# A change to a kernel

A Trainium2 kernel in Tile. Each change is traced through the code before it is run; then its result is given, and at the end why.

## The inputs

From the reference program:

~~~python
kernel_name = 'mk_xattn_ffn_d1_seqx_r4_db1f3e'
~~~

The reference program's inputs, by name, type and shape:

~~~text
x: float32 [32, 112, 512]
ctx_2048: float32 [32, 375, 512]
L0_xattn_q_w: float32 [512, 512]
L0_xattn_q_b: float32 [512]
L0_xattn_k_w: float32 [512, 512]
L0_xattn_k_b: float32 [512]
L0_xattn_v_w: float32 [512, 512]
L0_xattn_v_b: float32 [512]
L0_xattn_k_img_w: float32 [512, 512]
L0_xattn_k_img_b: float32 [512]
L0_xattn_v_img_w: float32 [512, 512]
L0_xattn_v_img_b: float32 [512]
L0_xattn_o_w: float32 [512, 512]
L0_xattn_o_b: float32 [512]
L0_xattn_norm_q_w: float32 [512]
L0_xattn_norm_k_w: float32 [512]
L0_xattn_norm_k_img_w: float32 [512]
L0_ffn_w_router: float32 [512]
L0_ffn_wq: float32 [512, 2048]
L0_ffn_bq: float32 [2048]
L0_ffn_wk: float32 [512, 1024]
L0_ffn_bk: float32 [1024]
L0_ffn_wv: float32 [512, 1024]
L0_ffn_bv: float32 [1024]
L0_ffn_wo: float32 [2048, 512]
L0_ffn_w_gate: float32 [512, 2048]
L0_ffn_w_up: float32 [512, 2048]
L0_ffn_w_down: float32 [2048, 512]
L0_ffn_ln1_w: float32 [512]
L0_ffn_ln2_w: float32 [512]
~~~

## The kernel

This version passes the check below.

~~~python
import math
from contextlib import ExitStack
import concourse.bass as bass
import concourse.tile as tile
from concourse import mybir
from concourse._compat import with_exitstack
from concourse.masks import make_identity
F32 = mybir.dt.float32
F16 = mybir.dt.float16
U32 = mybir.dt.uint32
AF = mybir.ActivationFunctionType
ALU = mybir.AluOpType
AX = mybir.AxisListType
PSUM = bass.MemoryType.PSUM
DRAM = bass.MemoryType.DRAM
D = 512
KC = 4
NH = 16
HD = 32
L = 112
IMG = 257
NT = 118
CAP = 14
WS = 64.0
FS = 32.0
ISQ = 1.0 / math.sqrt(128.0)
PASSES = ((0, 0), (0, 1), (1, 0))
SOON = 144
HALVES = ("msFssFsFmFsmsmFwFwF", "sFFssmwFsFsFsFmFFFwmmFF")
FORD = "KcKQQKOOtoKVVKqVKbVaVV"
T_RU = 3
T_RB = 2
T_FW = 12
T_PE = 3
T_PT = 3
T_PB = 3
T_COS = "VGV"
T_A = "Q01W2"
T_LQ = 3
T_LS = 1
T_LV = -1
T_H3 = 9
class Stream:
    def __init__(self, todo=()):
        self.todo = list(todo)
    def step(self):
        while self.todo:
            try:
                next(self.todo[0])
                return
            except StopIteration:
                self.todo.pop(0)
    def drain(self):
        while self.todo:
            self.step()
def once(f, *args):
    f(*args)
    yield
def also(f, *args):
    f(*args)
    return
    yield
def part(gen):
    if gen:
        next(gen, None)
    yield
@with_exitstack
def whole(ctx, tc, a, NB, out):
    nc = tc.nc
    V, S, G, T = nc.vector, nc.scalar, nc.gpsimd, nc.tensor
    NG = NB // 8
    R = 8 * CAP
    TT = R * NG
    def pool(stack, name, bufs, side=None, space=None):
        kw = {"side": side} if side else {}
        if space:
            kw["space"] = space
        return stack.enter_context(tc.tile_pool(name=name, bufs=bufs, **kw))
    p_k = pool(ctx, "pk", 2, space=PSUM)
    p_o = pool(ctx, "po", 1, space=PSUM)
    dr = pool(ctx, "dr", 1, space=DRAM)
    base = pool(ctx, "base", 1)
    sm = pool(ctx, "sm", 4)
    cL = pool(ctx, "cL", 1)
    wL = pool(ctx, "wL", 2)
    one = ExitStack()
    p_m = pool(one, "pm", 1, space=PSUM)
    p_s = pool(one, "ps", 2, space=PSUM)
    p_a = pool(one, "pa", 1, space=PSUM)
    cp = pool(one, "cl", 1)
    wk = pool(one, "wl", 2)
    two = ExitStack()
    cr = pool(two, "cr", 1, side="right")
    wr_ = pool(two, "wr", 2, side="right")
    mhalf = base.tile([128, 1], F32, name="mhalf")
    G.memset(mhalf, -0.5)
    scores = [base.tile([L, 8], F32, name=f"scores{t}") for t in range(NG)]
    x1d = [dr.tile([L * 8, D], F32, name=f"x1d{t}") for t in range(NG)]
    def raw_tile(p):
        return p.tile([128, D], F32, name="craw", bufs=3)
    def split(dst, src, scale):
        S.activation(dst[0], src, AF.Copy, scale=scale)
        V.scalar_tensor_tensor(dst[1], src, scale, dst[0], ALU.mult, ALU.subtract)
    def load_weight(p, name):
        w2 = p.tile([128, 2, KC, D], F16, name=f"w_{name}")
        for kc in range(KC):
            raw = raw_tile(wr_)
            nc.sync.dma_start(raw, a[name][:, kc])
            split((w2[:, 0, kc], w2[:, 1, kc]), raw, WS)
        return w2
    def bcast(p, name, P, n=D):
        t = p.tile([P, n], F32, name=f"bc_{name}")
        nc.sync.dma_start(t, a[name].broadcast_to([P, n]))
        return t
    def matmul3_steps(ps, hi, lo, w2):
        for kc in range(KC):
            if kc == 2:
                yield
            T.matmul(ps, lhsT=hi[:, kc], rhs=w2[:, 0, kc], start=(kc == 0), stop=False)
            T.matmul(ps, lhsT=hi[:, kc], rhs=w2[:, 1, kc], start=False, stop=False)
            T.matmul(ps, lhsT=lo[:, kc], rhs=w2[:, 0, kc], start=False, stop=(kc == KC - 1))
    def matmul3(*args):
        for _ in matmul3_steps(*args):
            pass
    def kbank():
        return p_k.tile([128, D], F32, name="pk")
    def obank():
        return p_o.tile([128, D], F32, name="po")
    def soon():
        return tc.high_priority(offset=SOON)
    ksI = [cr.tile([128, NH, 128], F16, name=f"ksI{i}") for i in range(2)]
    ksT = cr.tile([128, NH, 128], F16, name="ksT")
    for t in ksI + [ksT]:
        G.memset(t[:, :, 96:128], 0.0)
    for t in ksI:
        G.memset(t[:, :, 96:97], 1.0)
    G.memset(ksT[:, :, 97:98], 1.0)
    kTs = [(cr if i == 2 else cp).tile([128, NH, 384], F16, name=f"kT{i}") for i in range(3)]
    qsP = [cp.tile([L, NH, 128], F16, name=f"qs{i}") for i in range(2)]
    vI = [cp.tile([128, 2, NH, 33], F16, name=f"vI{i}") for i in range(4)]
    vT = [cp.tile([128, 2, NH, 2, 33], F16, name=f"vT{i}") for i in range(2)]
    PW = 4 * L + 16
    pP = [cp.tile([128, 3, 2, PW], F16, name=f"P{i}") for i in range(2)]
    def fill_constants():
        for t in qsP:
            G.memset(t[:, :, 96:128], 0.0)
        for t in vI:
            G.memset(t[:, 0, :, 32:33], 1.0)
            G.memset(t[:, 1, :, 32:33], 0.0)
        for t in vT:
            G.memset(t, 0.0)
            G.memset(t[:, 0, :, 1, 32:33], 1.0)
        for t in pP:
            G.memset(t[:, :, :, 4 * L :], 0.0)
    KCOLS = (0, 32, 64)
    QCOLS = (0, 64, 32)
    def rms_stack(ps, n, bias, w, dst, cols):
        ch, cl, cd = (dst[:n, :, c : c + HD] for c in cols)
        t = wr_.tile([128, NH, HD], F32, name="nrm", bufs=2)[:n]
        tf = t.rearrange("p a b -> p (a b)")
        with soon():
            V.tensor_tensor(tf, ps[:n], bias[:n], ALU.add)
        ss = sm.tile([128, 1], F32, name="ss")
        S.activation(cd, t, AF.Square, accum_out=ss[:n])
        r = sm.tile([128, 1], F32, name="rinv")[:n]
        G.tensor_scalar(r, ss[:n], 1.0 / D, 1e-6 * WS * WS, ALU.mult, ALU.add)
        G.tensor_tensor(r, r, mhalf[:n], ALU.pow)
        if w is None:
            S.activation(ch, t, AF.Copy, scale=r)
            V.scalar_tensor_tensor(cl, t, r, ch, ALU.mult, ALU.subtract)
        else:
            V.scalar_tensor_tensor(tf, tf, r, w[:n], ALU.mult, ALU.mult)
            S.copy(ch, t)
            G.tensor_tensor(cl, t, ch, ALU.subtract)
        V.tensor_copy(cd, ch)
    state = {b: {} for b in range(NB)}
    def load_chunk(b, c):
        craw = raw_tile(wr_)
        nc.sync.dma_start(craw, a["ctxt"][b, c].rearrange("p k n -> p (k n)"))
        chl = wr_.tile([128, 2, KC, 128], F16, name="chl", bufs=4)
        S.copy(chl[:, 0].rearrange("p k n -> p (k n)"), craw)
        V.tensor_tensor(chl[:, 1].rearrange("p k n -> p (k n)"), craw, chl[:, 0].rearrange("p k n -> p (k n)"), ALU.subtract)
        state[b][f"c{c}"] = chl
    def keys(b):
        kT = kTs[b % 3]
        for c in (1, 2, 0):
            chl = state[b][f"c{c}"]
            pk = kbank()
            yield from matmul3_steps(pk, chl[:, 0], chl[:, 1], wki if c else wkt)
            if c == 0:
                ks = ksT
                rms_stack(pk, NT, bkt, nkt, ks, KCOLS)
                nc.sync.dma_start(ks[NT:128].rearrange("p a b -> p (a b)"), lkd[b : b + 1].broadcast_to([10, NH * 128]))
            else:
                ks = ksI[c - 1]
                rms_stack(pk, 128, bki, nki, ks, KCOLS)
            nc.sync.dma_start_transpose(kT[:, :, 128 * c : 128 * c + 128], ks.rearrange("p a b -> p (a b)"))
            yield
    def batch_values(b):
        return [vT[b % 2], vI[2 * (b % 2)], vI[2 * (b % 2) + 1]]
    def values(b):
        for c in (1, 2, 0):
            vt = batch_values(b)[c]
            chl = state[b].pop(f"c{c}")
            pv = kbank()
            yield from matmul3_steps(pv, chl[:, 0], chl[:, 1], wvi if c else wvt)
            if c == 0:
                n, vh, vl = NT, vt[:NT, 0, :, 1, 0:32], vt[:NT, 1, :, 1, 0:32]
                nc.sync.dma_start(vt[NT : NT + 1].rearrange("p u a i b -> p (u a i b)"), lvd[b : b + 1])
            else:
                n, vh, vl = 128, vt[:, 0, :, 0:32], vt[:, 1, :, 0:32]
            pvv = pv[:n].rearrange("p (a b) -> p a b", a=NH)
            with soon():
                S.copy(vh, pvv)
                V.tensor_tensor(vl, pvv, vh, ALU.subtract)
            yield
    def rowpow(x, scale, eps):
        r = sm.tile([L, 1], F32, name="lnr")
        G.tensor_scalar(r, x, scale, eps, ALU.mult, ALU.add)
        G.tensor_tensor(r, r, mhalf[:L], ALU.pow)
        return r
    def layer_norm_stats(t):
        st = sm.tile([L, 6], F32, name="st")
        V.bn_stats(st, t)
        mv = sm.tile([L, 2], F32, name="mv")
        V.bn_aggr(mv, st)
        return mv[:, 0:1], rowpow(mv[:, 1:2], 1.0, 1e-5)
    def split_transpose(p, t, name, bufs):
        hl = wL.tile([L, 2, D], F16, name="hl", bufs=2)
        S.copy(hl[:, 0], t)
        G.tensor_tensor(hl[:, 1], t, hl[:, 0], ALU.subtract)
        tT = p.tile([128, 2, KC, L], F16, name=name, bufs=bufs)
        nc.sync.dma_start_transpose(tT.rearrange("p u k l -> p (u k) l"), hl.rearrange("p u d -> p (u d)"))
        return tT
    def load_queries(b):
        xt = wr_.tile([L, D], F32, name="xt", bufs=2)
        nc.sync.dma_start(xt, a["x"][b])
        m, r = layer_norm_stats(xt)
        V.tensor_scalar(xt, xt, m, r, ALU.subtract, ALU.mult)
        state[b]["xT"] = split_transpose(wr_, xt, "xT", 1)
    def queries(b):
        xT = state[b]["xT"]
        pq = kbank()
        yield from matmul3_steps(pq[:L], xT[:, 0], xT[:, 1], wq)
        qs = qsP[b % 2]
        rms_stack(pq, L, bq, None, qs, QCOLS)
        q1 = state[b]["q1"] = wk.tile([128, NH, L], F16, name="q1", bufs=2)
        nc.sync.dma_start_transpose(q1, qs.rearrange("p a b -> p (a b)"))
        yield
    def maxima(b, g):
        qs, q1, kT = qsP[b % 2], state[b]["q1"], kTs[b % 3]
        for h in range(4 * g, 4 * g + 4, 2):
            pm = p_m.tile([L, 2, 512], F32, name="pm")
            for j in range(2):
                T.matmul(pm[:, j, :384], lhsT=q1[0:96, h + j, :], rhs=kT[0:96, h + j, :], start=True, stop=True)
            V.tensor_reduce(qs[:, h : h + 2, 96:97], pm[:, :, NT:384], AX.X, ALU.max, negate=True)
            V.tensor_reduce(qs[:, h : h + 2, 97:98], pm[:, :, 0:NT], AX.X, ALU.max, negate=True)
            if h % 4 == 2:
                q2 = state[b][f"q2{g}"] = wk.tile([128, 4, L], F16, name="q2", bufs=3)
                nc.sync.dma_start_transpose(q2, qs[:, 4 * g : 4 * g + 4].rearrange("p a b -> p (a b)"))
            yield
    def score(b, g):
        kT, q2 = kTs[b % 3], state[b][f"q2{g}"]
        P = pP[(4 * b + g) % 2]
        for c in range(3):
            ps = p_s.tile([128, 512], F32, name="ps")
            for j in range(4):
                T.matmul(ps[:, L * j : L * j + L], lhsT=kT[:, 4 * g + j, 128 * c : 128 * c + 128], rhs=q2[:, j, :], start=True, stop=True)
            p32 = wk.tile([128, 4 * L], F32, name="p32", bufs=2)
            S.activation(p32, ps[:, : 4 * L], AF.Exp)
            S.activation(P[:, c, 0, : 4 * L], ps[:, : 4 * L], AF.Exp)
            e = G if (g + c) % 2 else V
            e.tensor_tensor(P[:, c, 1, : 4 * L], p32, P[:, c, 0, : 4 * L], ALU.subtract)
            yield
    def weigh(b, g):
        vs = batch_values(b)
        P = pP[(4 * b + g) % 2]
        if g == 0:
            state[b]["ao"] = wL.tile([L, NH, HD], F32, name="ao", bufs=2)
        ao = state[b]["ao"]
        pa = p_a.tile([128, 4, 2, 33], F32, name="pa")
        for j in range(4):
            h = 4 * g + j
            o = L * j
            for c in range(3):
                K = 128 if c else NT + 1
                to = pa[:, j, 0] if c else pa[:, j]
                for n, (u, w) in enumerate(PASSES):
                    T.matmul(to, lhsT=P[:K, c, w, o : o + 128], rhs=vs[c][:K, u, h], start=(j == c == n == 0), stop=(j == 3 and c == n == 2))
        rc = sm.tile([L, 4, 2, 1], F32, name="rc")
        V.reciprocal(rc, pa[:L, :, :, 32:33])
        an = wL.tile([L, 4, 2, HD], F32, name="an", bufs=1)
        V.tensor_tensor(an, pa[:L, :, :, 0:32], rc.broadcast_to([L, 4, 2, HD]), ALU.mult)
        G.tensor_tensor(ao[:, 4 * g : 4 * g + 4], an[:, :, 0], an[:, :, 1], ALU.add)
    def finish(b):
        aT = split_transpose(wL, state[b]["ao"].rearrange("p a b -> p (a b)"), "aT", 1)
        xr = wL.tile([L, D], F32, name="xr", bufs=1)
        nc.sync.dma_start(xr, a["x"][b])
        G.tensor_tensor(xr, xr, crow, ALU.add)
        yield
        po = obank()
        yield from matmul3_steps(po[:L], aT[:, 0], aT[:, 1], wo)
        x1 = xr
        V.scalar_tensor_tensor(x1, po[:L], 1.0 / (WS * WS), xr, ALU.mult, ALU.add)
        nc.sync.dma_start(x1d[b // 8][L * (b % 8) : L * (b % 8) + L], x1)
        m, r = layer_norm_stats(x1)
        hs = wL.tile([L, D], F32, name="hs", bufs=1)
        sc = sm.tile([L, 1], F32, name="sc")
        V.scalar_tensor_tensor(hs, x1, m, wr, ALU.subtract, ALU.mult, accum_out=sc)
        G.tensor_tensor(scores[b // 8][:, b % 8 : b % 8 + 1], sc, r, ALU.mult)
        ab = sm.tile([L, 2], F32, name="ab")
        V.scalar_tensor_tensor(ab[:, 1:2], m, -1.0, r, ALU.mult, ALU.mult)
        V.tensor_scalar(ab[:, 0:1], r, 1.0, 1.0, ALU.mult, ALU.add)
        S.activation(hs, x1, AF.Identity, scale=ab[:, 0:1], bias=ab[:, 1:2])
        nc.sync.dma_start(out[L * b : L * b + L], hs)
        yield
    def ok(b):
        return 0 <= b < NB
    nq = raw_tile(wr_)
    nc.sync.dma_start(nq, a["nq"].broadcast_to([128, D]))
    def key_constants(bias, norm):
        b, n = bcast(cr, bias, 128), bcast(cr, norm, 128)
        G.tensor_scalar(b, b, WS, 0.0, ALU.mult, ALU.add)
        V.scalar_tensor_tensor(n, n, 1.0 / math.sqrt(HD), nq, ALU.mult, ALU.mult)
        return b, n
    lkd = dr.tile([NB, NH * 128], F16, name="lkd")
    lvd = dr.tile([NB, 2 * NH * 66], F16, name="lvd")
    for c in (1, 2):
        load_chunk(0, c)
    wki = load_weight(cr, "kiw")
    bki, nki = key_constants("kib", "nki")
    lraw = raw_tile(wr_).rearrange("p (k n) -> p k n", k=KC)[:, :, :NB]
    nc.sync.dma_start(lraw, a["ctxl"])
    lhl = wr_.tile([128, 2, KC, 128], F16, name="chl", bufs=4)[:, :, :, :NB]
    S.copy(lhl[:, 0], lraw)
    V.tensor_tensor(lhl[:, 1], lraw, lhl[:, 0], ALU.subtract)
    load_chunk(0, 0)
    pl = kbank()
    matmul3(pl[:NB], lhl[:, 0], lhl[:, 1], wki)
    rms_stack(pl, NB, bki, nki, ksI[0], KCOLS)
    nc.sync.dma_start(lkd, ksI[0][:NB].rearrange("p a b -> p (a b)"))
    wkt = load_weight(cr, "kw")
    bkt, nkt = key_constants("kb", "nk")
    for _ in keys(0):
        pass
    load_queries(0)
    wq = load_weight(cr, "qw")
    bq = bcast(cr, "qb", L)
    G.tensor_scalar(bq, bq, WS, 0.0, ALU.mult, ALU.add)
    wvi = load_weight(cr, "viw")
    pl = kbank()
    matmul3(pl[:NB], lhl[:, 0], lhl[:, 1], wvi)
    lvs = vT[1][:NB]
    G.memset(lvs, 0.0)
    G.memset(lvs[:, 0, :, 0, 32:33], 1.0)
    plv = pl[:NB].rearrange("p (a b) -> p a b", a=NH)
    S.copy(lvs[:, 0, :, 0, 0:32], plv)
    V.tensor_tensor(lvs[:, 1, :, 0, 0:32], plv, lvs[:, 0, :, 0, 0:32], ALU.subtract)
    nc.sync.dma_start(lvd, lvs.rearrange("p u a i b -> p (u a i b)"))
    fill_constants()
    for _ in queries(0):
        pass
    wvt = load_weight(cr, "vw")
    for _ in values(0):
        pass
    if NB > 1:
        load_queries(1)
        load_chunk(1, 1)
        load_chunk(1, 2)
    wo = load_weight(cL, "ow")
    wr = bcast(base, "wr", 128)
    bvc = sm.tile([128, 2, KC], F32, name="bvc", bufs=1)
    nc.sync.dma_start(bvc, a["bvcol"])
    bvs = sm.tile([128, KC], F32, name="bvs", bufs=1)
    V.tensor_tensor(bvs, bvc[:, 0], bvc[:, 1], ALU.add)
    V.tensor_scalar_mul(bvs, bvs, WS)
    bvh = sm.tile([128, 2, KC], F16, name="bvh", bufs=1)
    V.tensor_copy(bvh[:, 0], bvs)
    V.tensor_tensor(bvh[:, 1], bvs, bvh[:, 0], ALU.subtract)
    crow = bcast(cL, "ob", L)
    bvx = wL.tile([128, 2, KC, L], F16, name="aT", bufs=1)
    V.tensor_copy(bvx, bvh.unsqueeze(3).broadcast_to([128, 2, KC, L]))
    pc = kbank()
    matmul3(pc[:L], bvx[:, 0], bvx[:, 1], wo)
    V.scalar_tensor_tensor(crow, pc[:L], 1.0 / (WS * WS), crow, ALU.mult, ALU.add)
    wr = wr[:L]
    FH, FKV, I = 16, 8, 2048
    E = {}
    rows, sel, gate, seld = {}, {}, {}, {}
    kF, vF, PT = {}, {}, {}
    ident = base.tile([128, 128], F32, name="ident")
    make_identity(nc, ident)
    boff = base.tile([8, 1], F32, name="boff")
    nc.sync.dma_start(boff, a["f_boff"])
    hT = base.tile([128, 2, KC, TT], F16, name="hT")
    def rms_split_T(x, hl, dst, t):
        ss = sm.tile([R, 1], F32, name="fss")
        S.activation(hl[:, 0], x, AF.Square, accum_out=ss)
        r = rowpow(ss, 1.0 / D, 1e-6)
        S.activation(hl[:, 0], x, AF.Copy, scale=r)
        V.scalar_tensor_tensor(hl[:, 1], x, r, hl[:, 0], ALU.mult, ALU.subtract)
        nc.sync.dma_start_transpose(dst.rearrange("p u k l -> p (u k) l")[:, :, R * t : R * t + R], hl.rearrange("p u d -> p (u d)"))
    def gather_x1(dst, t):
        G.indirect_dma_start(out=dst, out_offset=None, in_=x1d[t], in_offset=bass.IndirectOffsetOnAxis(ap=rows[t][:, 1:2], axis=0))
    def pick(t):
        pt = obank()
        T.transpose(pt[:8, :L], scores[t], ident[:L, :L])
        sc = base.tile([8, L], F32, name="sct")
        V.tensor_copy(sc, pt[:8, :L])
        idx = base.tile([8, 16], U32, name="idx")
        m8 = base.tile([8, 16], F32, name="m8")
        V.max(m8[:, 0:8], sc)
        V.max_index(idx[:, 0:8], m8[:, 0:8], sc)
        V.match_replace(sc, m8[:, 0:8], sc, -3.0e38)
        V.max(m8[:, 8:16], sc)
        V.max_index(idx[:, 8:16], m8[:, 8:16], sc)
        neg = base.tile([8, 16], F32, name="neg")
        V.memset(neg, -1.0e6)
        V.tensor_scalar(neg[:, :CAP], idx[:, :CAP], -1.0, 0.0, ALU.mult, ALU.add)
        srt = base.tile([8, 16], F32, name="srt")
        V.max(srt[:, 0:8], neg)
        V.match_replace(neg, srt[:, 0:8], neg, -2.0e6)
        V.max(srt[:, 8:16], neg)
        pos = base.tile([8, 3, CAP], U32, name="pos")
        V.tensor_scalar(pos[:, 0], srt[:, :CAP], -1.0, 0.0, ALU.mult, ALU.add)
        V.tensor_scalar(pos[:, 1], srt[:, :CAP], -1.0, boff, ALU.mult, ALU.add)
        V.tensor_scalar(pos[:, 2], pos[:, 1], 1.0, float(8 * L * t), ALU.mult, ALU.add)
        idd = dr.tile([3, 8, CAP], U32, name=f"idd{t}")
        nc.sync.dma_start(idd.rearrange("i b k -> b i k"), pos)
        ids = rows[t] = base.tile([R, 3], U32, name=f"ids{t}")
        nc.sync.dma_start(ids, idd.rearrange("i b k -> (b k) i"))
    def select(t, s1, hl):
        gather_x1(s1, t)
        m, r = layer_norm_stats(s1)
        V.tensor_scalar(s1, s1, m, r, ALU.subtract, ALU.mult)
        rms_split_T(s1, hl, hT, t)
        if t < NG - 1:
            seld[t] = dr.tile([R, D], F32, name=f"seld{t}")
            nc.sync.dma_start(seld[t], s1)
        s = sm.tile([R, 1], F32, name="fsc")
        V.scalar_tensor_tensor(hl[:, 0], s1, 1.0, wr, ALU.mult, ALU.mult, accum_out=s)
        gt = gate[t] = base.tile([R, 1], F32, name=f"gate{t}")
        S.activation(gt, s, AF.Exp, scale=-1.0)
        V.tensor_scalar(gt, gt, 1.0, 1.0, ALU.add, ALU.mult)
        V.reciprocal(gt, gt)
    def open_early():
        two.close()
        E["c"] = pool(ctx, "fec", 1, side="right")
        E["w"] = pool(ctx, "few", 2, side="right")
        fc = E["c"]
        ln = E["ln"] = fc.tile([128, 3, KC], F32, name="ln")
        nc.sync.dma_start(ln[:, 0:2], a["f_ln"])
        V.tensor_scalar_mul(ln[:, 2], ln[:, 0], FS * ISQ)
        V.tensor_scalar_mul(ln[:, 0:2], ln[:, 0:2], FS)
        bqk = E["bqk"] = fc.tile([128, FH + FKV], F32, name="bqk")
        nc.sync.dma_start(bqk, a["f_bqk"])
        V.tensor_scalar_mul(bqk[:, :FH], bqk[:, :FH], FS)
        V.tensor_scalar_mul(bqk[:, FH:], bqk[:, FH:], FS * ISQ)
        bv = E["bv"] = fc.tile([2, 2, D], F16, name="bv")
        bl = E["w"].tile([2, 2, D], F16, name="craw", bufs=3)
        for g in range(2):
            raw = raw_tile(E["w"])[:2]
            nc.sync.dma_start(raw, a["f_bv"][:, D * g : D * g + D].broadcast_to([2, D]))
            split((bv[:, g], bl[:, g]), raw, FS)
        nc.sync.dma_start(bv[1:2], bl[1:2])
        E["ones"] = fc.tile([2, R], F16, name="ones")
        V.memset(E["ones"], 1.0)
        E["csT"] = fc.tile([128, 2, TT], F32, name="csT")
        for g in range(2):
            kF[g] = fc.tile([128, 4, 2, TT], F16, name=f"fk{g}")
    order = []
    for name, n, i in (("f_wv", 2, 0), ("f_wk", 2, 2), ("f_wq", 4, 0), ("f_wv", 2, 0)):
        order += [(name, k, g, i) for g in range(n) for k in (0, 2)]
    order += [("f_wo", 2 * k, 0, None) for k in range(8)]
    order += [(name, k, g, 1) for g in range(4) for name in ("f_wg", "f_wu") for k in (0, 2)]
    order += [("f_wd", 2 * k, 0, None) for k in range(8)]
    ready = []
    def fetch():
        if not order:
            return
        name, k, g, i = order.pop(0)
        w2 = E["w"].tile([128, 2, 2, 512], F16, name="fw2", bufs=T_FW)
        for j in range(2):
            raw = raw_tile(E["w"])
            nc.sync.dma_start(raw, a[name][:, k + j, 512 * g : 512 * g + 512])
            hi, lo = w2[:, 0, j], w2[:, 1, j]
            if i is None:
                G.tensor_scalar(hi, raw, FS, 0.0, ALU.mult, ALU.add)
                V.scalar_tensor_tensor(lo, raw, FS, hi, ALU.mult, ALU.subtract)
            else:
                f = E["ln"][:, i, k + j : k + j + 1]
                S.activation(hi, raw, AF.Copy, scale=f)
                V.scalar_tensor_tensor(lo, raw, f, hi, ALU.mult, ALU.subtract)
        ready.append(w2)
    def weights():
        fetch()
        return ready.pop(0)
    def weights2():
        return [weights() for _ in range(2)]
    def positions(t):
        csT = E["csT"]
        cs = E["w"].tile([R, 256], F32, name="cs", bufs=1)
        G.indirect_dma_start(out=cs, out_offset=None, in_=a["f_cs"], in_offset=bass.IndirectOffsetOnAxis(ap=rows[t][:, 0:1], axis=0))
        for i in range(2):
            pt = obank()
            T.transpose(pt[:, :R], cs[:, 128 * i : 128 * i + 128], ident[:R, :R])
            V.tensor_scalar_mul(csT[:, i, R * t : R * t + R], pt[:, :R], 1.0 / FS)
    def colmm(ps, w2, j, rT, lo, hi, start=True, stop=True):
        for kc in range(KC):
            for n, (u, v) in enumerate(PASSES):
                T.matmul(ps, lhsT=w2[kc // 2][:, u, kc % 2, 128 * j : 128 * j + 128], rhs=rT[:, v, kc, lo:hi], start=(start and kc == 0 and n == 0), stop=(stop and kc == KC - 1 and n == 2))
    TA, NA = R * (NG - 1), NG - 1
    def rotate(u, w, cos, sin, hi, lo, eng):
        shape = hi.shape
        nc.sync.dma_start(w[0:64], u[64:128])
        nc.sync.dma_start(w[64:128], u[0:64])
        if len(shape) == 3:
            u, w = (t.rearrange("p (h n) -> p h n", h=shape[1]) for t in (u, w))
        (V if eng == "V" else G).tensor_tensor(u, u, cos, ALU.mult)
        V.tensor_tensor(w, w, sin, ALU.mult)
        G.tensor_tensor(u, u, w, ALU.add)
        S.copy(hi, u)
        G.tensor_tensor(lo, u, hi, ALU.subtract)
    def project(dst, c, w2, j, eng):
        csT = E["csT"]
        ps = kbank()[:, :TA]
        colmm(ps, w2, j, hT, 0, TA)
        u = E["w"].tile([128, TA], F32, name="ru", bufs=T_RU)
        S.activation(u, ps, AF.Identity, bias=E["bqk"][:, c : c + 1])
        w = E["w"].tile([128, TA], F32, name="rw", bufs=T_RU)
        rotate(u, w, csT[:, 0, :TA], csT[:, 1, :TA], dst[:, j, 0, :TA], dst[:, j, 1, :TA], eng)
    def project_last(dst, c, w2, eng):
        cos, sin = (E["csT"][:, i : i + 1, TA:TT].broadcast_to([128, 4, R]) for i in range(2))
        ps = kbank()[:, : 4 * R]
        for j in range(4):
            colmm(ps[:, R * j : R * j + R], w2, j, hT, TA, TT, start=(j == 0), stop=(j == 3))
        u = E["w2"].tile([128, 4 * R], F32, name="rub", bufs=T_RB)
        V.tensor_tensor(u.rearrange("p (h n) -> p h n", h=4), ps.rearrange("p (h n) -> p h n", h=4), E["bqk"][:, c : c + 4].unsqueeze(2).broadcast_to([128, 4, R]), ALU.add)
        w = E["w2"].tile([128, 4 * R], F32, name="rwb", bufs=T_RB)
        rotate(u, w, cos, sin, dst[:, :, 0, TA:TT], dst[:, :, 1, TA:TT], eng)
    def fvalues(g, t, w2):
        if t not in vF:
            vF[t] = (E["c"] if t < NA else E["c2"]).tile([R, 2, 1024], F16, name=f"fv{t}")
        cols = slice(512 * g, 512 * g + 512)
        ps = kbank()[:R]
        T.matmul(ps, lhsT=E["ones"], rhs=E["bv"][:, g], start=True, stop=False)
        for kc in range(KC):
            for m, (u, v) in enumerate(PASSES):
                T.matmul(ps, lhsT=hT[:, u, kc, R * t : R * t + R], rhs=w2[kc // 2][:, v, kc % 2], start=False, stop=(kc == KC - 1 and m == 2))
        S.copy(vF[t][:, 0, cols], ps)
        V.tensor_tensor(vF[t][:, 1, cols], ps, vF[t][:, 0, cols], ALU.subtract)
    kw = {}
    def early():
        for g in range(2):
            w2 = weights2()
            for t in range(NG - 1):
                fvalues(g, t, w2)
        for g in range(2):
            kw[g] = weights2()
            for j in range(4):
                project(kF[g], FH + 4 * g + j, kw[g], j, T_COS[0])
    fin = {}
    def start_finish(b):
        fin[b] = finish(b)
        next(fin[b])
    def start_select(i):
        if i % 8 == 1 and 8 < i < NB:
            pick(i // 8 - 1)
        if i % 8 == 3 and 8 < i < NB:
            select(i // 8 - 1, wL.tile([R, D], F32, name="xr", bufs=1), wL.tile([R, 2, D], F16, name="hl", bufs=2))
    for i in range(NB + 1):
        k, v, q = (keys(i + 1), values(i + 1), queries(i + 1)) if ok(i + 1) else (None,) * 3
        if i == NB - 1:
            open_early()
            for t in range(NG - 1):
                positions(t)
        heavy = {"K": k, "V": v, "Q": q, "O": fin.get(i - 2)}
        light = {
            "c": (load_chunk, i + 1, 0), "a": (load_chunk, i + 2, 1), "b": (load_chunk, i + 2, 2),
            "q": (load_queries, i + 2), "o": (start_finish, i - 1), "t": (start_select, i),
        }
        st = {x: Stream() for x in "mFsw"}
        st["F"].todo = [part(heavy[x]) if x in heavy else also(*light[x]) for x in FORD if x in heavy or ok(light[x][1])]
        if ok(i):
            st["m"].todo = [maxima(i, g) for g in range(4)]
        for half in range(2):
            ab = i if half else i - 1
            if ok(ab):
                gs = (0, 1) if half else (2, 3)
                st["s"].todo += [score(ab, g) for g in gs]
                st["w"].todo += [once(weigh, ab, g) for g in gs]
            for x in HALVES[half]:
                st[x].step()
        for x in "smFw":
            st[x].drain()
    one.close()
    for b in sorted(fin):
        for _ in fin[b]:
            pass
    E["c2"] = pool(ctx, "flc", 1)
    E["w2"] = pool(ctx, "flw", 2)
    p_f = pool(ctx, "pf", 5, space=PSUM)
    fc, fw = E["c2"], E["w2"]
    pick(NG - 1)
    sel[NG - 1] = wL.tile([R, D], F32, name="ao", bufs=2)
    select(NG - 1, sel[NG - 1], wL.tile([R, 2, D], F16, name="hl", bufs=2))
    for _ in range(4):
        fetch()
    early()
    def bank():
        return p_f.tile([128, 512], F32, name="pf")
    maskl, maskr = (fc.tile([R, R], F16, name=f"mask{i}") for i in range(2))
    mraw = E["w"].tile([R, 2, R], F32, name="cs", bufs=1)
    nc.sync.dma_start(mraw, a["f_mask"])
    V.tensor_copy(maskl, mraw[:, 0])
    V.tensor_copy(maskr, mraw[:, 1])
    qa = [fc.tile([128, 4, 2, TT], F16, name=f"fa{g}") for g in range(4)]
    NBA = (NA - 1) * (NA - 1) + NA
    pba = [fc.tile([R, 2, NBA, 128], F16, name=f"pba{i}") for i in range(T_PB)]
    pbb = [fc.tile([R, 2, NG, 128], F16, name=f"pbb{i}") for i in range(T_PB)]
    used = {i + (NA - 1) * j for i in range(NA) for j in range(i + 1)}
    for t in pba:
        G.memset(t[:, :, :, R:], 0.0)
        for k in set(range(NBA)) - used:
            G.memset(t[:, :, k], 0.0)
    for t in pbb:
        G.memset(t[:, :, :, R:], 0.0)
    def softmax(h, i, hi, lo):
        q, k, j = qa[h // 4][:, h % 4], kF[h // 8], h // 2 % 4
        o, e = R * i, R * i + R
        ps = bank()
        for m, (u, v) in enumerate(PASSES):
            T.matmul(ps[:R, :e], lhsT=q[:, u, o:e], rhs=k[:, j, v, :e], start=(m == 0), stop=False)
        T.matmul(ps[:R, o:e], lhsT=maskl, rhs=maskr, start=False, stop=True)
        mx = sm.tile([R, 1], F32, name="fmx")
        V.tensor_reduce(mx, ps[:R, :e], AX.X, ALU.max, negate=True)
        pe = fw.tile([R, TT], F32, name="fpe", bufs=T_PE)
        sd = sm.tile([R, 1], F32, name="fsd")
        S.activation(pe[:, :e], ps[:R, :e], AF.Exp, bias=mx, accum_out=sd)
        V.reciprocal(sd, sd)
        pev = pe[:, :e].rearrange("p (j k) -> p j k", k=R)
        S.activation(hi, pev, AF.Copy, scale=sd)
        V.scalar_tensor_tensor(lo, pev, sd, hi, ALU.mult, ALU.subtract)
    def softmax_a(h, i):
        p = pba[h % T_PB]
        b = slice(i, i + (NA - 1) * i + 1, NA - 1) if i else slice(0, 1)
        softmax(h, i, p[:, 0, b, 0:R], p[:, 1, b, 0:R])
        if i == NA - 1:
            PT[h] = fw.tile([128, 2 * NBA, R], F16, name="fpa", bufs=T_PT)
            nc.sync.dma_start_transpose(PT[h], p.rearrange("p u k l -> p (u k l)"))
    def weigh_a(h):
        v0 = 128 * (h // 2)
        P = PT.pop(h).rearrange("p (u k) l -> p u (k l)", u=2)
        ps = obank()
        for j in range(NA):
            b = R * (j + (NA - 1) * j)
            for m, (u, v) in enumerate(PASSES):
                T.matmul(ps[:, R * j : TA], lhsT=vF[j][:, u, v0 : v0 + 128], rhs=P[:R, v, b : b + TA - R * j], start=(j == 0 and m == 0), stop=(j == NA - 1 and m == 2))
        d = qa[h // 4][:, h % 4]
        S.copy(d[:, 0, :TA], ps[:, :TA])
        V.tensor_tensor(d[:, 1, :TA], ps[:, :TA], d[:, 0, :TA], ALU.subtract)
    def softmax_b(h):
        p = pbb[h % T_PB]
        softmax(h, NG - 1, p[:, 0, :, 0:R], p[:, 1, :, 0:R])
        PT[h] = fw.tile([128, 2 * NG, R], F16, name="fpb", bufs=T_PT)
        nc.sync.dma_start_transpose(PT[h], p.rearrange("p u k l -> p (u k l)"))
    def weigh_b(h, ps):
        v0 = 128 * (h // 2)
        P = PT.pop(h)
        for j in range(NG):
            for m, (u, v) in enumerate(PASSES):
                T.matmul(ps[:, R * (h % 4) : R * (h % 4) + R], lhsT=vF[j][:, u, v0 : v0 + 128], rhs=P[:R, NG * v + j], start=(h % 4 == j == m == 0), stop=(h % 4 == 3 and j == NG - 1 and m == 2))
        if h % 4 == 3:
            d = qa[h // 4]
            pv = ps[:, : 4 * R].rearrange("p (h n) -> p h n", h=4)
            S.copy(d[:, :, 0, TA:TT], pv)
            V.tensor_tensor(d[:, :, 1, TA:TT], pv, d[:, :, 0, TA:TT], ALU.subtract)
    wq2 = {}
    def last_tile():
        positions(NG - 1)
        for g in range(2):
            project_last(kF[g], FH + 4 * g, kw[g], T_COS[2])
            yield
        for g in range(4):
            project_last(qa[g], 4 * g, wq2[g], T_COS[2])
            yield
            if g < 2:
                fvalues(g, NG - 1, weights2())
                yield
    late = last_tile()
    for s in range(-T_LQ, FH - T_LV):
        hq, hs, hv = s + T_LQ, s + T_LS, s + T_LV
        for x in T_A:
            if x == "Q":
                if hq < FH:
                    if hq % 4 == 0:
                        wq2[hq // 4] = weights2()
                    project(qa[hq // 4], hq, wq2[hq // 4], hq % 4, T_COS[1])
            elif x == "W":
                if 0 <= hv < FH:
                    weigh_a(hv)
            elif 0 <= hs < FH and int(x) < NA:
                softmax_a(hs, int(x))
        if s >= T_H3:
            next(late, None)
    for _ in late:
        pass
    for h in range(FH + 2):
        if h < FH:
            softmax_b(h)
        if h >= 2:
            if h % 4 == 2:
                pw = obank()
            weigh_b(h - 2, pw)
    aF = [qa[h // 4][:, h % 4] for h in range(FH)]
    for t, n in zip(range(NG - 1), ("ao", "hs", "xr")):
        sel[t] = wL.tile([R, D], F32, name=n, bufs=2 if n == "ao" else 1)
        nc.sync.dma_start(sel[t], seld[t])
    def rowmm(lhs, done):
        n = len(lhs)
        ws = [weights() for _ in range(n // 2)]
        for t in range(NG):
            ps = bank()[:R]
            for c in range(n):
                for m, (u, v) in enumerate(PASSES):
                    T.matmul(ps, lhsT=lhs[c][:, u, R * t : R * t + R], rhs=ws[c // 2][:, v, c % 2], start=(c == 0 and m == 0), stop=(c == n - 1 and m == 2))
            done(t, ps)
    xf, xf2 = {}, {}
    h2T = base.tile([128, 2, KC, TT], F16, name="hT")
    def after_wo(t, ps):
        if t % 2 == 0:
            xf2[t // 2] = E["c"].tile([R, 2, D], F32, name=f"fv{t // 2}")
        xf[t] = xf2[t // 2][:, t % 2]
        V.scalar_tensor_tensor(xf[t], ps, 1.0 / (FS * FS), sel[t], ALU.mult, ALU.add)
        rms_split_T(xf[t], wL.tile([R, 2, D], F16, name="hl", bufs=2), h2T, t)
    rowmm(aF, after_wo)
    rest = {}
    for t in range(NG):
        xg = fw.tile([R, D], F32, name="fpa", bufs=T_PT)
        gather_x1(xg, t)
        rest[t] = p = (E["c"] if t % 2 else fc).tile([R, D], F32, name=("pba0", "fv2", "fv3", "fk0")[t])
        V.tensor_tensor(p, xf[t], sel[t], ALU.subtract)
        V.scalar_tensor_tensor(p, p, gate[t], sel[t], ALU.mult, ALU.add)
        G.tensor_tensor(p, p, xg, ALU.add)
        V.tensor_scalar_mul(gate[t], gate[t], 1.0 / FS)
    ma = [fc.tile([128, 4, 2, TT], F16, name=f"fa{g}") for g in range(4)]
    mT = [ma[c // 4][:, c % 4] for c in range(16)]
    def gated(c, pg, pu):
        s = fw.tile([128, TT], F32, name="rub", bufs=T_RB)
        S.activation(s, pg[:, :TT], AF.Silu, scale=1.0 / FS)
        m = fw.tile([128, TT], F32, name="rwb", bufs=T_RB)
        V.scalar_tensor_tensor(m, pu[:, :TT], 1.0 / FS, s, ALU.mult, ALU.mult)
        S.copy(mT[c][:, 0], m)
        G.tensor_tensor(mT[c][:, 1], m, mT[c][:, 0], ALU.subtract)
    for g in range(I // 512):
        wg, wu = weights2(), weights2()
        for h in range(2):
            ps = [(kbank(), bank()) for j in range(2)]
            for lo, hi in ((0, TA), (TA, TT)) if g == h == 0 else ((0, TT),):
                for j in range(2):
                    for b, w2 in zip(ps[j], (wg, wu)):
                        colmm(b[:, lo:hi], w2, 2 * h + j, h2T, lo, hi)
            for j in range(2):
                gated(4 * g + 2 * h + j, *ps[j])
    def after_down(t, ps):
        p = fw.tile([R, D], F32, name="fpa", bufs=T_PT)
        V.scalar_tensor_tensor(p, ps, gate[t], rest[t], ALU.mult, ALU.add)
        G.indirect_dma_start(out=out, out_offset=bass.IndirectOffsetOnAxis(ap=rows[t][:, 2:3], axis=0), in_=p, in_offset=None)
    rowmm(mT, after_down)
def _layout(inputs):
    import numpy as np
    g = {k: np.asarray(v) for k, v in inputs.items()}
    ctx = g["ctx_2048"]
    nb = ctx.shape[0]
    tok = np.concatenate([ctx[:, IMG:], ctx[:, : IMG - 1]], axis=1)
    r = {"x": g["x"]}
    tok = np.stack([tok[:, 0:128], tok[:, NT : NT + 128], tok[:, NT + 128 : NT + 256]], axis=1)
    r["ctxt"] = tok.transpose(0, 1, 3, 2).reshape(nb, 3, KC, 128, 128).transpose(0, 1, 3, 2, 4)
    r["ctxl"] = ctx[:, IMG - 1].T.reshape(KC, 128, nb).transpose(1, 0, 2)
    p = "L0_xattn_"
    for s, n in (("qw", "q_w"), ("kw", "k_w"), ("vw", "v_w"), ("kiw", "k_img_w"), ("viw", "v_img_w"), ("ow", "o_w")):
        r[s] = g[p + n].T.reshape(KC, 128, D).transpose(1, 0, 2)
    for s, n in (("qb", "q_b"), ("kb", "k_b"), ("kib", "k_img_b"), ("ob", "o_b"), ("nq", "norm_q_w"), ("nk", "norm_k_w"), ("nki", "norm_k_img_w")):
        r[s] = g[p + n].reshape(1, D)
    r["bvcol"] = np.stack([g[p + "v_b"].reshape(KC, 128).T, g[p + "v_img_b"].reshape(KC, 128).T], axis=1)
    f = "L0_ffn_"
    r["wr"] = g[f + "w_router"].reshape(1, D)
    for s, n in (("f_wq", "wq"), ("f_wk", "wk"), ("f_wv", "wv"), ("f_wo", "wo"), ("f_wg", "w_gate"), ("f_wu", "w_up"), ("f_wd", "w_down")):
        w = g[f + n]
        r[s] = w.reshape(w.shape[0] // 128, 128, w.shape[1]).transpose(1, 0, 2)
    r["f_bqk"] = np.concatenate([g[f + "bq"].reshape(16, 128), g[f + "bk"].reshape(8, 128)], axis=0).T
    r["f_bv"] = g[f + "bv"].reshape(1, 1024)
    r["f_ln"] = np.stack([g[f + "ln1_w"].reshape(KC, 128).T, g[f + "ln2_w"].reshape(KC, 128).T], axis=1)
    inv = 1.0 / np.float32(10000.0) ** (np.arange(0, 128, 2, dtype=np.float32) / np.float32(128))
    ang = np.arange(L, dtype=np.float32)[:, None] * inv.astype(np.float32)
    c, s = np.cos(ang), np.sin(ang)
    r["f_cs"] = np.concatenate([c, c, -s, s], axis=1).astype(np.float32)
    n = 8 * CAP
    r["f_mask"] = np.stack([np.eye(n) * 60000.0, np.triu(np.ones((n, n)), 1) * -60000.0], axis=1).astype(np.float32)
    r["f_boff"] = (np.arange(8) * L).astype(np.float32).reshape(8, 1)
    return {k: np.ascontiguousarray(v) for k, v in r.items()}
def kernel(**inputs):
    import concourse.bacc as _bacc
    from concourse.bass_utils import run_bass_kernel_spmd as _run
    lay = _layout(inputs)
    nb = lay["x"].shape[0]
    nc = _bacc.Bacc("TRN2", target_bir_lowering=False, num_devices=1)
    a = {k: nc.dram_tensor(f"in_{k}", v.shape, mybir.dt.from_np(v.dtype), kind="ExternalInput").ap() for k, v in lay.items()}
    out = nc.dram_tensor("out_0", (nb * L, D), F32, kind="ExternalOutput").ap()
    with tile.TileContext(nc, schedule_with_timeline_sim=True) as tc:
        whole(tc, a, nb, out)
    r = _run(nc, [{f"in_{k}": v for k, v in lay.items()}], core_ids=[0])
    return r.results[0]["out_0"].reshape(nb, L, D)
~~~

## The check

Each version is built for the chip and then run in the instruction-level simulator with its race detector on. The run must end, and the outputs must be finite and agree with the reference within bounds. A version can fail by a data race, a semaphore race, a deadlock, NaN or inf, wrong values, a read of memory that it has not written, or a refusal by the build. The simulator fills memory that was never written with NaN and refuses most reads of bytes that still belong to an earlier tile. Tile gives a tile its slot at its first write; tiles of one tag take their slots in the order in which the code first writes them, while other ready work may be reordered; a deadlock over slots is found when the kernel is built.

## Change 1, to the kernel above

~~~diff
--- before.py
+++ after.py
@@ -28,6 +28,12 @@
 SOON = 144
 HALVES = ("msFssFsFmFsmsmFwFwF", "sFFssmwFsFsFsFmFFFwmmFF")
 FORD = "KcKQQKOOtoKVVKqVKbVaVV"
+T_PL = "VGVGVGVGVGVG"
+T_CL = "VVV"
+T_SM = 0
+T_SE = 0
+T_SW = 0
+T_SO = 0
 T_RU = 3
 T_RB = 2
 T_FW = 12
@@ -104,7 +110,7 @@
     def load_weight(p, name):
         w2 = p.tile([128, 2, KC, D], F16, name=f"w_{name}")
         for kc in range(KC):
-            raw = raw_tile(wr_)
+            raw = stage.pop(0)
             nc.sync.dma_start(raw, a[name][:, kc])
             split((w2[:, 0, kc], w2[:, 1, kc]), raw, WS)
         return w2
@@ -126,8 +132,8 @@
         return p_k.tile([128, D], F32, name="pk")
     def obank():
         return p_o.tile([128, D], F32, name="po")
-    def soon():
-        return tc.high_priority(offset=SOON)
+    def soon(n=SOON):
+        return tc.high_priority(offset=n)
     ksI = [cr.tile([128, NH, 128], F16, name=f"ksI{i}") for i in range(2)]
     ksT = cr.tile([128, NH, 128], F16, name="ksT")
     for t in ksI + [ksT]:
@@ -135,7 +141,13 @@
     for t in ksI:
         G.memset(t[:, :, 96:97], 1.0)
     G.memset(ksT[:, :, 97:98], 1.0)
-    kTs = [(cr if i == 2 else cp).tile([128, NH, 384], F16, name=f"kT{i}") for i in range(3)]
+    kTs = {}
+    def key_tile(i):
+        kTs[i] = (cr if i == 2 else cp).tile([128, NH, 384], F16, name=f"kT{i}")
+    key_tile(0)
+    stage = [t[:, i] for t in (cp.tile([128, 6, D], F32, name="kT1"), cr.tile([128, 6, D], F32, name="kT2")) for i in range(6)]
+    nq = stage.pop()
+    stage = stage[:11] + 4 * stage[7:11]
     qsP = [cp.tile([L, NH, 128], F16, name=f"qs{i}") for i in range(2)]
     vI = [cp.tile([128, 2, NH, 33], F16, name=f"vI{i}") for i in range(4)]
     vT = [cp.tile([128, 2, NH, 2, 33], F16, name=f"vT{i}") for i in range(2)]
@@ -179,7 +191,7 @@
         nc.sync.dma_start(craw, a["ctxt"][b, c].rearrange("p k n -> p (k n)"))
         chl = wr_.tile([128, 2, KC, 128], F16, name="chl", bufs=4)
         S.copy(chl[:, 0].rearrange("p k n -> p (k n)"), craw)
-        V.tensor_tensor(chl[:, 1].rearrange("p k n -> p (k n)"), craw, chl[:, 0].rearrange("p k n -> p (k n)"), ALU.subtract)
+        (G if T_CL[c] == "G" else V).tensor_tensor(chl[:, 1].rearrange("p k n -> p (k n)"), craw, chl[:, 0].rearrange("p k n -> p (k n)"), ALU.subtract)
         state[b][f"c{c}"] = chl
     def keys(b):
         kT = kTs[b % 3]
@@ -253,8 +265,9 @@
             pm = p_m.tile([L, 2, 512], F32, name="pm")
             for j in range(2):
                 T.matmul(pm[:, j, :384], lhsT=q1[0:96, h + j, :], rhs=kT[0:96, h + j, :], start=True, stop=True)
-            V.tensor_reduce(qs[:, h : h + 2, 96:97], pm[:, :, NT:384], AX.X, ALU.max, negate=True)
-            V.tensor_reduce(qs[:, h : h + 2, 97:98], pm[:, :, 0:NT], AX.X, ALU.max, negate=True)
+            with soon(T_SM):
+                V.tensor_reduce(qs[:, h : h + 2, 96:97], pm[:, :, NT:384], AX.X, ALU.max, negate=True)
+                V.tensor_reduce(qs[:, h : h + 2, 97:98], pm[:, :, 0:NT], AX.X, ALU.max, negate=True)
             if h % 4 == 2:
                 q2 = state[b][f"q2{g}"] = wk.tile([128, 4, L], F16, name="q2", bufs=3)
                 nc.sync.dma_start_transpose(q2, qs[:, 4 * g : 4 * g + 4].rearrange("p a b -> p (a b)"))
@@ -267,9 +280,10 @@
             for j in range(4):
                 T.matmul(ps[:, L * j : L * j + L], lhsT=kT[:, 4 * g + j, 128 * c : 128 * c + 128], rhs=q2[:, j, :], start=True, stop=True)
             p32 = wk.tile([128, 4 * L], F32, name="p32", bufs=2)
-            S.activation(p32, ps[:, : 4 * L], AF.Exp)
-            S.activation(P[:, c, 0, : 4 * L], ps[:, : 4 * L], AF.Exp)
-            e = G if (g + c) % 2 else V
+            with soon(T_SE):
+                S.activation(p32, ps[:, : 4 * L], AF.Exp)
+                S.activation(P[:, c, 0, : 4 * L], ps[:, : 4 * L], AF.Exp)
+            e = G if T_PL[3 * g + c] == "G" else V
             e.tensor_tensor(P[:, c, 1, : 4 * L], p32, P[:, c, 0, : 4 * L], ALU.subtract)
             yield
     def weigh(b, g):
@@ -288,9 +302,11 @@
                 for n, (u, w) in enumerate(PASSES):
                     T.matmul(to, lhsT=P[:K, c, w, o : o + 128], rhs=vs[c][:K, u, h], start=(j == c == n == 0), stop=(j == 3 and c == n == 2))
         rc = sm.tile([L, 4, 2, 1], F32, name="rc")
-        V.reciprocal(rc, pa[:L, :, :, 32:33])
+        with soon(T_SW):
+            V.reciprocal(rc, pa[:L, :, :, 32:33])
         an = wL.tile([L, 4, 2, HD], F32, name="an", bufs=1)
-        V.tensor_tensor(an, pa[:L, :, :, 0:32], rc.broadcast_to([L, 4, 2, HD]), ALU.mult)
+        with soon(T_SW):
+            V.tensor_tensor(an, pa[:L, :, :, 0:32], rc.broadcast_to([L, 4, 2, HD]), ALU.mult)
         G.tensor_tensor(ao[:, 4 * g : 4 * g + 4], an[:, :, 0], an[:, :, 1], ALU.add)
     def finish(b):
         aT = split_transpose(wL, state[b]["ao"].rearrange("p a b -> p (a b)"), "aT", 1)
@@ -301,7 +317,8 @@
         po = obank()
         yield from matmul3_steps(po[:L], aT[:, 0], aT[:, 1], wo)
         x1 = xr
-        V.scalar_tensor_tensor(x1, po[:L], 1.0 / (WS * WS), xr, ALU.mult, ALU.add)
+        with soon(T_SO):
+            V.scalar_tensor_tensor(x1, po[:L], 1.0 / (WS * WS), xr, ALU.mult, ALU.add)
         nc.sync.dma_start(x1d[b // 8][L * (b % 8) : L * (b % 8) + L], x1)
         m, r = layer_norm_stats(x1)
         hs = wL.tile([L, D], F32, name="hs", bufs=1)
@@ -316,8 +333,6 @@
         yield
     def ok(b):
         return 0 <= b < NB
-    nq = raw_tile(wr_)
-    nc.sync.dma_start(nq, a["nq"].broadcast_to([128, D]))
     def key_constants(bias, norm):
         b, n = bcast(cr, bias, 128), bcast(cr, norm, 128)
         G.tensor_scalar(b, b, WS, 0.0, ALU.mult, ALU.add)
@@ -325,28 +340,34 @@
         return b, n
     lkd = dr.tile([NB, NH * 128], F16, name="lkd")
     lvd = dr.tile([NB, 2 * NH * 66], F16, name="lvd")
-    for c in (1, 2):
-        load_chunk(0, c)
+    load_chunk(0, 1)
     wki = load_weight(cr, "kiw")
-    bki, nki = key_constants("kib", "nki")
     lraw = raw_tile(wr_).rearrange("p (k n) -> p k n", k=KC)[:, :, :NB]
     nc.sync.dma_start(lraw, a["ctxl"])
     lhl = wr_.tile([128, 2, KC, 128], F16, name="chl", bufs=4)[:, :, :, :NB]
     S.copy(lhl[:, 0], lraw)
     V.tensor_tensor(lhl[:, 1], lraw, lhl[:, 0], ALU.subtract)
-    load_chunk(0, 0)
+    load_chunk(0, 2)
+    nc.sync.dma_start(nq, a["nq"].broadcast_to([128, D]))
+    bki, nki = key_constants("kib", "nki")
+    bkt, nkt = key_constants("kb", "nk")
     pl = kbank()
     matmul3(pl[:NB], lhl[:, 0], lhl[:, 1], wki)
-    rms_stack(pl, NB, bki, nki, ksI[0], KCOLS)
-    nc.sync.dma_start(lkd, ksI[0][:NB].rearrange("p a b -> p (a b)"))
+    ksL = pP[1].rearrange("p c u w -> p (c u w)")[:, : NH * 128].rearrange("p (a b) -> p a b", a=NH)
+    G.memset(ksL[:NB, :, 96:128], 0.0)
+    G.memset(ksL[:NB, :, 96:97], 1.0)
+    rms_stack(pl, NB, bki, nki, ksL, KCOLS)
+    nc.sync.dma_start(lkd, ksL[:NB].rearrange("p a b -> p (a b)"))
+    load_chunk(0, 0)
     wkt = load_weight(cr, "kw")
-    bkt, nkt = key_constants("kb", "nk")
     for _ in keys(0):
         pass
     load_queries(0)
     wq = load_weight(cr, "qw")
     bq = bcast(cr, "qb", L)
     G.tensor_scalar(bq, bq, WS, 0.0, ALU.mult, ALU.add)
+    for _ in queries(0):
+        pass
     wvi = load_weight(cr, "viw")
     pl = kbank()
     matmul3(pl[:NB], lhl[:, 0], lhl[:, 1], wvi)
@@ -358,8 +379,6 @@
     V.tensor_tensor(lvs[:, 1, :, 0, 0:32], plv, lvs[:, 0, :, 0, 0:32], ALU.subtract)
     nc.sync.dma_start(lvd, lvs.rearrange("p u a i b -> p (u a i b)"))
     fill_constants()
-    for _ in queries(0):
-        pass
     wvt = load_weight(cr, "vw")
     for _ in values(0):
         pass
@@ -368,7 +387,7 @@
         load_chunk(1, 1)
         load_chunk(1, 2)
     wo = load_weight(cL, "ow")
-    wr = bcast(base, "wr", 128)
+    wr = bcast(base, "wr", 128)[:L]
     bvc = sm.tile([128, 2, KC], F32, name="bvc", bufs=1)
     nc.sync.dma_start(bvc, a["bvcol"])
     bvs = sm.tile([128, KC], F32, name="bvs", bufs=1)
@@ -383,7 +402,8 @@
     pc = kbank()
     matmul3(pc[:L], bvx[:, 0], bvx[:, 1], wo)
     V.scalar_tensor_tensor(crow, pc[:L], 1.0 / (WS * WS), crow, ALU.mult, ALU.add)
-    wr = wr[:L]
+    key_tile(1)
+    key_tile(2)
     FH, FKV, I = 16, 8, 2048
     E = {}
     rows, sel, gate, seld = {}, {}, {}, {}
~~~

### Trace

1. Hunks in order.
- Constants: T_PL, T_CL and four offsets of 0.
- `load_weight`: staging comes from `stage.pop(0)` instead of tag "craw" of `wr_`.
- `soon(n=SOON)`: takes an offset.
- kT hunk: `kTs` becomes a dict filled by `key_tile`. F32 tiles named kT1 and kT2 serve as staging, and `nq` is their last piece.
- `load_chunk`, `maxima`, `score`, `weigh`, `finish`: an engine choice by string, and priority blocks.
- The old `nq` load is removed.
- Prologue: loads reordered. The learned-key stack is built in `ksL`, a view of pP[1], instead of ksI[0]. `queries(0)` moves from after `fill_constants()` to before it.
- `wr` is sliced early; `key_tile(1)` and `key_tile(2)` come after the crow work.

2. Is the staging list long enough? Two tiles of 6 pieces give 12. `nq = stage.pop()` takes piece 5 of kT2, leaving 11. `stage[:11] + 4 * stage[7:11]` gives 11 + 16 = 27 entries. `load_weight` is called for kiw, kw, qw, viw, vw and ow, 4 pops each, so 24 pops. The list is long enough.

3. Which pieces are reused? The first 11 pops take kT1 pieces 0-5 and kT2 pieces 0-4. Pop 12 is index 11, which is stage[7], kT2 piece 1. It was read by the fourth kw `split` and is now refilled for the last kc of qw. Both are accesses to one tile, so the new DMA is ordered after the old `split` by Tile's dependency tracking. Piece 5 of kT2, which holds `nq`, is not in 7..10, so it is never overwritten by staging. That suspicion closes on the slice bounds.

4. Do the slots of kT1 and kT2 fit? The staging tile is 6*512*4 = 12288 bytes per partition; a kT tile is 16*384*2 = 12288. The tag has one slot of the same size, so there is no growth. `key_tile(1)` is first written in `keys(1)`, within the loop at i = 0, and `key_tile(2)` in `keys(2)` at i = 1. The last staging reads are the `wo` splits, and `nq` is read only in the two `key_constants` calls; both come earlier in the code and depend on nothing from keys(1). There is no cycle. `kTs[b % 3]` for b = 0 finds `key_tile(0)`, made at the start. Closed.

5. Is `nq` written before it is read? `nc.sync.dma_start(nq, a["nq"].broadcast_to([128, D]))` now precedes both `key_constants` calls, and those read `nq`. Closed by that line.

6. Does `ksL` have every byte written before its DMA out? pP[1] is [128, 3, 2, 464], 2784 F16 per partition flattened, and the view takes 2048. The memset of 96:128 and then 96:97 covers the tail for :NB rows. `rms_stack` with KCOLS (0, 32, 64) writes 0:96. The DMA reads `ksL[:NB]`, all 128 columns, so it is complete. Later `fill_constants` zeroes `t[:, :, :, 4 * L :]` of pP, after that DMA by tracked dependency, and `score` rewrites `: 4 * L` before `weigh` reads it. The pad is right again.

7. Does ksI[0] keep its constants? Its memsets of 96:128 and 96:97 stay at the top, and only `keys` now writes 0:96. `ksT` rows NT:128 still come from `lkd`, written before `keys(0)`. Closed.

8. Do the "chl" tiles, 4 slots, still turn over? First writes in order: chunk (0,1), lhl, chunk (0,2), chunk (0,0). The fifth, chunk (1,1), and the sixth, chunk (1,2), wait until slots of earlier tiles come free. (0,1) is released by `values(0)`, lhl by the wvi matmul. Both readers precede in the code and need nothing later. No deadlock there.

9. Engines and priorities. `T_CL = "VVV"` keeps VectorE for the chunk subtraction. T_PL puts G on odd indexes, where `e.tensor_tensor(P[:, c, 1, : 4 * L], p32, ...)` has SBUF operands only, so the rule that GpSimd cannot touch PSUM is kept. The offset blocks with 0 wrap unchanged instructions; what offset 0 does in the scheduler is not printed, but priority does not change dependencies.

10. The moved `queries(0)`. What does it read? `rms_stack(pq, L, bq, None, qs, QCOLS)` with QCOLS (0, 64, 32) writes ch to columns 0:32, cl to 64:96 and cd to 32:64 of each head of qsP[0]. Columns 96:128 are not touched. Then `nc.sync.dma_start_transpose(q1, qs.rearrange("p a b -> p (a b)"))` reads all 16*128 columns of the 112 rows.

11. Who writes qsP[0] columns 96:128 before that transpose? The candidates are `for t in qsP: G.memset(t[:, :, 96:128], 0.0)` inside `fill_constants`, and the two `tensor_reduce` writes of 96:97 and 97:98 in `maxima`. `fill_constants()` is now called after `queries(0)`, after the wvi matmul and the lvd store. `maxima(0, g)` runs only in the main loop. In the old order `fill_constants()` stood just before `queries(0)`. So on this version nothing has written those 32 columns of each head when the transpose reads them.

12. Can scheduling rescue it? The memset comes later in the code and overlaps bytes that the transpose reads, so Tile records it as a write after a read: the memset waits for the transpose. The read before any write is therefore fixed on every schedule. qsP[0] has its own tag in `cp`, one slot, and no earlier tile leaves data under it.

13. Does it reach a value? The unwritten columns become q1 partitions 96:128, and `maxima` takes `q1[0:96, h + j, :]`, so the matmul does not consume them. By the second transpose, into q2, the columns hold zeros plus the maxima. Output values would not be spoiled. But the read itself is of never-written bytes, 16*32 columns in 112 rows, which the check names as a failure. The kernel elsewhere zeroes pads that only a transposing DMA reads: `G.memset(t[:, :, :, R:], 0.0)` for pba, whose transposed rows R:128 are then skipped by `P[:R]`.

14. Other moved pieces: lvs in vT[1] is built before `fill_constants` zeroes it, as before, with its store in between. `wr` at [:L] matches its uses in `finish` and `select`, both on 112 rows.

15. Weighing. The staging, the `ksL` view and the late `key_tile` calls close. The one fault is certain on every schedule: the first transpose of qsP[0] will read columns 96:128 before any write. It should be met in the prologue, as a read of unwritten memory; the remaining doubt is that the bytes are never consumed by a matmul, and that the simulator might report the NaN instead.

Verdict before the run: it reads memory that it has not written, or goes out of bounds (chance of passing: 10 in 100).

### Result

The version read memory that it had not written, or went out of bounds.

~~~text
RuntimeError: Attempt to read data for sbuf tensor qs0_118 (id: 17) accessed memory that's partially uninitialized
~~~

## Trying a fix

Steps 10 to 13 found this. The message's `qs0_118` is the tile of `qsP[0]`, name `qs0`: the transpose in the moved `queries(0)` reads columns 96:128 before `fill_constants` clears them. Only the `qsP` memset may move: `fill_constants` must still clean `vT[1]` after the `lvd` store.

~~~diff
--- before.py
+++ after.py
@@ -150,4 +150,6 @@
     stage = stage[:11] + 4 * stage[7:11]
     qsP = [cp.tile([L, NH, 128], F16, name=f"qs{i}") for i in range(2)]
+    for t in qsP:
+        G.memset(t[:, :, 96:128], 0.0)
     vI = [cp.tile([128, 2, NH, 33], F16, name=f"vI{i}") for i in range(4)]
     vT = [cp.tile([128, 2, NH, 2, 33], F16, name=f"vT{i}") for i in range(2)]
@@ -155,6 +157,4 @@
     pP = [cp.tile([128, 3, 2, PW], F16, name=f"P{i}") for i in range(2)]
     def fill_constants():
-        for t in qsP:
-            G.memset(t[:, :, 96:128], 0.0)
         for t in vI:
             G.memset(t[:, 0, :, 32:33], 1.0)
~~~

Columns 0:96 come from `rms_stack` and 96:128 now from a memset that precedes both transposes in the code, so every byte read is written. `maxima` overwrites 96:98 later, as before. No tile is added, and `qs0` and `qs1` each have their own slot, so space and slot order hold. The remaining risk is a second fault behind the first, in the staging tiles that share tags `kT1` and `kT2` or in `ksL`; their counts and orders close on recount. Chance of passing: 88 in 100.

The patched version passed the check.

The run confirms that the early `qsP` memset cures the fault; the patched version was not run on a chip. It adds no more order than needed and keeps the change, including the moved `queries(0)`. The memset could also stand just before that call. The sentence "Only the `qsP` memset may move" in the try is too strict: the `vI` fill could move too, and so could the `pP` fill, as long as it does not land between the writes of `ksL`, which is a view of `pP[1]`, and the store to `lkd`. The fill of `vT[1]` is what must follow the `lvd` store. No hunk was tested alone.

## Why change 1 failed

A transposing DMA reads its whole source, so each column of it needs a write earlier in the code, even where no matmul uses the result; the rule comes from the check. Before the change, `fill_constants()` just ahead of `queries(0)` supplied that.

On a chip no harm is seen in the code: the unwritten columns become q1 partitions 96:128, and `maxima` takes `q1[0:96, h + j, :]`.

The trace in hindsight. Steps 10 to 12 decided it. Recounts agree: 27 staging entries for 24 pops, 2784 F16 per partition of pP[1], 12288 bytes for each kT slot.

Step 15's doubt, whether NaN would be reported instead, is settled: the read itself was refused. Step 9 left open what offset 0 does in the scheduler; the patched version keeps those blocks and passed. The staging reuse, `ksL` and the late `key_tile` calls, closed in steps 3, 4 and 6, also stand in that passing version.

To carry over. When a call is moved ahead of code that fills constants, list all the bytes that the call reads, with the unused pad that a transposing DMA reads, and find for each a write that comes earlier in the code.
